# A change to a kernel

A Trainium2 kernel in raw Bass. Each change is traced through the code before it is run; then its result is given, and at the end why.

## The inputs

The reference program's inputs, by name, type and shape:

~~~text
x: float32 [4096, 64]
adj: float32 [4096, 4096]
L0_gnn_W: float32 [64, 64]
L0_gnn_b: float32 [64]
L1_gnn_W: float32 [64, 64]
L1_gnn_b: float32 [64]
L1_gnn_scale: float32 []
L1_gnn_Wq: float32 [64, 64]
L1_gnn_bq: float32 [64]
L1_gnn_scale_q: float32 []
L1_gnn_Wk: float32 [64, 64]
L1_gnn_bk: float32 [64]
L1_gnn_scale_k: float32 []
L1_gnn_att_bias: float32 []
L1_gnn_att_scale: float32 []
L2_gnn_weight: float32 [64, 64]
L2_gnn_bias: float32 [64]
L3_gnn_weight: float32 [64, 64]
L3_gnn_bias: float32 [64]
~~~

## The kernel

This version passes the check below. Parts that the changes do not touch are left out, as marked.

~~~python
import concourse.bass as bass
from concourse import mybir
from contextlib import ExitStack
F32 = mybir.dt.float32
BF16 = mybir.dt.bfloat16
F16 = mybir.dt.float16
U8 = mybir.dt.uint8
I16 = mybir.dt.int16
ALU = mybir.AluOpType
ACT = mybir.ActivationFunctionType
AX = mybir.AxisListType
N = 4096
D = 64
P = 128
T = N // P
BANK = 512
EPS = 1e-5
UNIT = 2 * BANK
HALF = N // 2
RING = 4
RING0 = 8
G = 2
TG = T // G
# ... lines 24 to 39 left out
ROT = 2
# ... lines 41 to 48 left out
         + [(S, p) for S in range(NS // 2, NS) for p in triangle1(S)])
NU = len(UNITS)
N0 = sum(p < T // 4 for S, p in UNITS)
HALVED = (4, 5, 6, 7)
# ... lines 53 to 58 stand in the diff
          54: ("agg2_copied", 4), 57: ("turned_out", 3), 58: ("z_out", 3)}
CAUGHT = 16
TANH_TOP = 7.90531110763549805
TANH_NUM = (-2.76076847742355e-16, 2.00018790482477e-13, -8.60467152213735e-11, 5.12229709037114e-08,
# ... lines 63 to 74 left out
    S, p = UNITS[n]
    return p >= 2 * S + 2 or S in HALVED and p == 2 * S
def images(n):
    S, p = UNITS[n]
    return range(0 if p >= 2 * S + 2 else ST // 2, ST)
def first_col(n):
    S, p = UNITS[n]
    return PAIR if S in HALVED and p == 2 * S + 1 else 0
# ... lines 83 to 94 left out
def graph_layers(nc, x, adj_t, codes, w0_t, b0, w1_t, b1, wq_t, bq, wk_t, bk, scalars, w2, b2, w3, b3, out):
    ctx = ExitStack()
    with ctx:
# ... lines 98 to 100 left out
        def sem(name):
            if name not in named:
                named[name] = ctx.enter_context(nc.semaphore(name))
            return named[name]
        ring = sb("ring", [P, RING, HALF])
        X = sb("X", [P, T, D])
        H = sb("H", [P, T, D])
        Y = sb("Y", [P, T, ROWS])
        TA = sb("TA", [P, N])
        TB = sb("TB", [P, N])
# ... lines 111 to 120 left out
        bias = sb("bias", [P, 6, D])
# ... lines 122 to 125 left out
        scal = sb("scal", [P, 5])
# ... lines 127 to 132 left out
        st = [sb(f"st{k}", [P, T]) for k in range(10)]
# ... lines 134 to 136 left out
        tri_above = sb("tri_above", [P, P], BF16)
        tri_rest = sb("tri_rest", [P, P], BF16)
        tm = {k: sb(f"time_{k}", [P, T]) for k in ("h", "q", "k")}
        agg_v, agg_y = sb("agg_v", [P, T]), sb("agg_y", [P, T])
        cen = nodes(slot(10))
        sqr = nodes(slot(11))
        def grp(ap, g):
            return ap[:, g * TG:(g + 1) * TG]
        def over_c(v, g):
            return grp(v, g).unsqueeze(2).broadcast_to([P, TG, D])
        def banks(a, b):
            return PS[:, a * BANK:b * BANK]
# ... lines 149 to 159 left out
        root, lnr = units_of(0, ROT), units_of(2, ROT)
# ... lines 161 to 182 left out
        def z_banks(n):
            return banks(4 + 2 * (n % ROT), 6 + 2 * (n % ROT))
# ... lines 185 to 193 left out
        def code_loaded(q):
            k, n = q % CODES, 16 * (q // CODES + 1)
            return (f"adj_loaded{k}", LOADS2(k) + n) if k < RING0 else (f"code_loaded{k}", n)
# ... lines 197 to 199 left out
                return Hflat[:, (k - 14) * UNIT:(k - 13) * UNIT].bitcast(BF16)
            k = (5, 6, 11, 18, 7, 19, 0, 1, 2, 3, 4, 16, 22, 17)[k]
            return work[:, k * UNIT:(k + 1) * UNIT].bitcast(BF16)
# ... lines 203 to 208 stand in the diff
        def S3(a, b, k):
            at = a // TG * HALF
            v = TB[:, at:at + 3 * HALF // 4].bitcast(BF16).rearrange("p (t s c) -> p t s c", t=TG, s=3)
            return v[:, a % TG:a % TG + b - a, k, :]
        def linear_out(q, last=False):
            a, b = GROUPS[q]
            bank = (1, 3 if last else 1, 2)[q]
            return PS[:, bank * BANK:bank * BANK + (b - a) * D].rearrange("p (t c) -> p t c", c=D)
        adj_tiles = adj_t.rearrange("(t p) n -> t p n", p=P)
        code_tiles = codes.rearrange("(t p) n -> t p n", p=P)
        x_nodes = x.rearrange("(t p) c -> p t c", p=P)
# ... lines 220 to 223 left out
        def ring0(k):
            return ring[:, k, :] if k < RING else slot(k - RING)
        BEFORE = {"h": 0, "q": G, "k": 2 * G}
        LOADS0 = 16 * (2 * T // RING0)
        LOADS1 = LOADS0 + 16 * (2 * T // RING)
        def LOADS2(k):
            return LOADS1 if k < RING else LOADS0
# ... lines 231 to 238 stand in the diff
                h, jt = divmod(s, T)
                return adj_tiles[jt, :, h * HALF:(h + 1) * HALF]
# ... lines 241 to 251 stand in the diff
                    sp.dma_start(wbd[wname][r * D:(r + 1) * D, r * D:(r + 1) * D], wsrc).then_inc(sem("weights_loaded"), 16)
            def free0(s):
                sp.wait_ge(sem("agg0_done"), s)
                sp.wait_ge(sem("deg_added"), s)
            for h in range(2):
                if h:
                    for k in range(RING0):
                        free0(h * T + k - RING0 + 1)
                        sp.dma_start(ring0(k), tile0(h, T - 1 - k)).then_inc(sem(f"adj_loaded{k}"), 16)
                with sp.Fori(1, T // RING0) as it:
                    for k in range(RING0):
                        jt = it * (-RING0) + (T - 1 - k)
                        free0(it * RING0 + (h * T + k - RING0 + 1))
                        sp.dma_start(ring0(k), tile0(h, jt)).then_inc(sem(f"adj_loaded{k}"), 16)
            for k in range(RING):
                sp.wait_ge(sem("agg0_done"), 2 * T - RING0 + k + 1)
                sp.wait_ge(sem("deg_added"), 2 * T - RING0 + k + 1)
                load(k, tile(k))
            for s in range(RING, 2 * T):
                sp.wait_ge(sem("prob_ready"), 2 * (s - RING + 1))
                load(s % RING, tile(s))
            for n in range(NU):
                S, p = UNITS[n]
                k = n % RING2
                if n >= RING2:
                    sp.wait_ge(sem("agg2_near"), n - RING2 + 1)
                    if mirrored(n - RING2):
                        sp.wait_ge(sem("agg2_far"), mirrors(n - RING2))
                elif k < RING:
                    sp.wait_ge(sem("prob_ready"), 2 * (2 * T - RING + k + 1))
                else:
                    sp.wait_ge(sem("flipped"), G)
                sp.dma_start(near(n).rearrange("p (q n) -> p q n", q=2),
# ... lines 285 to 290 left out
            for k in range(MADE):
                sp.wait_ge(sem(f"codes_stored{k}"), 2 * T // MADE * 16)
            def store(g):
                sp.wait_ge(sem("result_ready"), g + 1)
                sp.dma_start(grp(out_nodes, g), grp(X, g)).then_inc(sem("stored"), 16)
            def store_quarter(a):
                t = TG + a * TG // 2
                sp.wait_ge(sem("quarter_ready"), a + 1)
                sp.dma_start(out_nodes[:, t:t + TG // 2], X[:, t:t + TG // 2]).then_inc(sem("stored"), 16)
            for q in range(2 * T):
                h, t, _ = step_of(q)
                if q in (0, 4, 8, 12):
                    n = NU - RING2 + (0, 1, 3, 4)[q // 4]
                    sp.wait_ge(sem("agg2_near"), n + 1)
                    sp.wait_ge(sem("agg2_far"), mirrors(n))
                if q >= CODES:
                    sp.wait_ge(sem("pw_ready_a"), q - CODES + 1)
                    sp.wait_ge(sem("pw_ready_v"), q - CODES + 1)
# ... lines 309 to 313 left out
            sp.wait_ge(sem("stored"), 16 * 3)
        @block.gpsimd
        def _(pool):
            chain = [0]
            def link(ins):
                chain[0] += 1
                ins.then_inc(sem("pool_chain"), 1)
                pool.wait_ge(sem("pool_chain"), chain[0])
            for w in wbd.values():
                nc.gpsimd.memset(w[:, :], 0.0).then_inc(sem("wbd_zeroed"), 1)
            nc.gpsimd.memset(ones[:, :], 1.0).then_inc(sem("consts_ready"), 1)
            nc.gpsimd.memset(bones[:, :], 1.0).then_inc(sem("consts_ready"), 1)
# ... lines 326 to 328 left out
            nc.gpsimd.tensor_copy(identh[:, :], ident[:, :]).then_inc(sem("consts_ready"), 1)
            nc.gpsimd.tensor_copy(identb[:, :], ident[:, :]).then_inc(sem("consts_ready"), 1)
            link(nc.gpsimd.memset(tri_above[:, :], -1.0))
            link(nc.gpsimd.affine_select(out=tri_above[:, :], in_=tri_above[:, :], compare_op=ALU.is_ge, fill=0.0,
                                         base=0, pattern=[[-1, P]], channel_multiplier=1))
            nc.gpsimd.affine_select(out=tri_above[:, :], in_=tri_above[:, :], compare_op=ALU.not_equal, fill=float(MAX_NEIGH),
                                    base=0, pattern=[[-1, P]], channel_multiplier=1).then_inc(sem("consts_ready"), 1)
            link(nc.gpsimd.memset(tri_rest[:, :], -1.0))
            link(nc.gpsimd.affine_select(out=tri_rest[:, :], in_=tri_rest[:, :], compare_op=ALU.is_ge, fill=0.0,
                                         base=0, pattern=[[1, P]], channel_multiplier=-1))
# ... lines 339 to 345 stand in the diff
                    link(nc.gpsimd.memset(brow[:, :, :], 0.0))
                if n == 1:
                    link(nc.gpsimd.tensor_copy(bcut[0][:, :, :], bias[:, :, :]))
                if n == 2:
                    link(nc.gpsimd.tensor_tensor(brem[:, :, :], bias[:, :, :], bcut[0][:, :, :], ALU.subtract))
# ... lines 351 to 365 left out
            def add_x1(name, count):
                pool.wait_ge(sem(name), count)
                nc.gpsimd.tensor_tensor(grp(X, 1), grp(X, 1), grp(cen, 1), ALU.add).then_inc(sem("x1_added"), 1)
# ... lines 369 to 407 left out
            for g in range(G):
                pool.wait_ge(sem("parts3_ready"), len(GROUPS))
                pool.wait_ge(sem("biases_loaded"), 16 * 7)
# ... lines 411 to 413 left out
        def _(pe):
            mm = nc.tensor.matmul
# ... lines 416 to 421 left out
            def to_nodes_bank(rhs, at, dst, a, b=None):
                if b is not None:
                    bias_rows(b, dst + a)
                for q in range(4):
                    o = banks(dst + a, dst + a + 1).rearrange("p (r b c) -> p b r c", r=2, b=4)
                    ins = mm(o[:, q, :, :], TA[:, at + a * BANK + q * P:at + a * BANK + (q + 1) * P], rhs,
                             start=b is None, stop=True, skip_group_check=True)
                return ins
            def bias_rows(b, bank):
                return mm(banks(bank, bank + 1).rearrange("p (t c) -> p t c", c=D), bones[0:96, :],
                          brow[0:96, b:b + 1, :].broadcast_to([96, BANK // D, D]), start=True, stop=True)
            def flip(src, g, dst):
                for u in range(g * TG // 2, (g + 1) * TG // 2):
# ... lines 435 to 437 left out
            def linear(w, b, g, dst):
                for a in (2 * g, 2 * g + 1):
                    if b is not None:
                        bias_rows(b, dst + a)
                    for u in range(4 * a, 4 * a + 4):
                        ins = mm(PS[:, dst * BANK + u * P:dst * BANK + (u + 1) * P], TA[:, u * P:(u + 1) * P], w,
                                 start=b is None, stop=True, skip_group_check=True)
                return ins
# ... lines 446 to 455 stand in the diff
                              H[:, T - 1 - s % T, :], ring0(k)[:, c * BANK:(c + 1) * BANK], first)
                ins.then_inc(sem("agg0_done"), 1)
                for u in range(2):
                    if not first:
                        pe.wait_ge(sem("codes_made"), s * 2 + (u - 1))
                        counts((k - 1) % 4, u, tri_rest[:, :])
                    if u == 0:
                        pe.wait_ge(sem("mask_ready"), s + 1)
                    counts(k % 4, u, tri_above[:, :], first).then_inc(sem("counts_ready"), 1)
# ... lines 465 to 469 left out
            for h in range(2):
                if h:
                    pe.wait_ge(sem("codes_made"), 2 * T * h)
                for k in range(RING0):
                    tile0(h, h * T + k, k, (h * T // RING0 + 1) * 16, k == 0)
# ... lines 475 to 485 left out
            pe.wait_ge(sem("deg_added"), 2 * T)
# ... lines 487 to 489 left out
            for g in range(G):
                pe.wait_ge(sem("feats_ready_l1"), g + 1)
                flip(H, g, 0).then_inc(sem("flipped"), 1)
# ... lines 493 to 658 left out
            def through(q, w, b_row):
                a, b = GROUPS[q]
                bank = (1, 3 if b_row is None else 1, 2)[q]
# ... lines 662 to 666 left out
                ins.then_inc(sem("through"), 1)
# ... lines 668 to 762 left out
            def step3(q):
                h, t, first = step_of(q)
# ... lines 765 to 805 left out
        def _(act):
            def one(name, out_ap, in_ap, func, wait, **kw):
                act.wait_ge(sem(wait[0]), wait[1])
                nc.scalar.activation(out_ap, in_ap, func, **kw).then_inc(sem(name), 1)
            chain = [0]
            def power_of(name, dst, src, exponent, wait, before=0, groups=range(G)):
                for m, g in enumerate(groups):
                    act.wait_ge(sem(wait), before + m + 1)
                    nc.scalar.activation(grp(dst, g), grp(src, g), ACT.Ln).then_inc(sem("act_chain"), 1)
                for g in groups:
                    chain[0] += 1
                    act.wait_ge(sem("act_chain"), chain[0])
# ... lines 818 to 830 stand in the diff
                    if u == 0 and stored is not None:
                        act.wait_ge(sem(f"codes_stored{k}"), stored)
                    nc.scalar.activation(made[:, k, u * UNIT:(u + 1) * UNIT], PS[:, (4 + 2 * u) * BANK:(6 + 2 * u) * BANK],
                                         ACT.Relu).then_inc(sem("codes_made"), 1)
                act.wait_ge(sem("codes_made"), s * 2 + 2)
                act.dma_start(code_tiles[at, :, h * HALF:(h + 1) * HALF], made[:, k, :]).then_inc(sem(f"codes_stored{k}"), 16)
# ... lines 837 to 847 stand in the diff
                with act.Fori(1, T // MADE) as it:
                    for k in range(MADE):
                        make_code(h, it * MADE + (h * T + k), k, it * MADE + k, it * 16 + h * T // MADE * 16)
# ... lines 851 to 853 left out
            def lorentz_squares(tag, first, g):
                act.wait_ge(sem(f"lin_{tag}"), g + 1)
                z = z_of(first, g)
                if tag == "k":
                    act.wait_ge(sem("point_summed"), G + g + 1)
                nc.scalar.activation(grp(sqr, g)[:, :, 0:D - 1], z[:, :, 1:D], ACT.Square).then_inc(sem("point_sq"), 1)
                nc.scalar.activation(grp(tm[tag], g), z[:, :, 0], ACT.Exp, scale=-1.0).then_inc(sem("point_exp"), 1)
            def lorentz_root(tag):
                power_of("point_root", st[4], st[3], 0.5, "point_ratio", BEFORE[tag])
# ... lines 863 to 883 left out
            def sigm(s, u):
# ... lines 885 to 888 left out
                nc.scalar.activation(att[:, u, :], PS[:, (4 + 2 * u) * BANK:(6 + 2 * u) * BANK], ACT.Sigmoid,
                                     bias=att_sc[:, 2:3], scale=att_sc[:, 1:2]).then_inc(sem("att_ready"), 1)
            def root_of(name, wait, before, g):
                nc.scalar.preload_act_table_set("natural_log_exp_and_others")
                power_of(name, st[2], st[1], -0.5, wait, before, (g,))
            def rows_out(c, src, ready):
                one("zr_out", TB[:, c], src, ACT.Copy, ready)
            def first_half1(o):
                if o == 1:
                    one("sums_out1", TA[:, 0:UNIT], PS[:, 0:UNIT], ACT.Copy, ("agg1_done", 2 * T))
                if o == 4:
                    one("sup_sq", grp(sqr, 0), banks(0, 2).rearrange("p (t c) -> p t c", t=TG), ACT.Square, ("support_ready", 1))
# ... lines 901 to 909 stand in the diff
                    r = (o - 19) // 3
                    rows_out(slice(r * UNIT, (r + 1) * UNIT), PS[:, 0:UNIT], ("z_flipped", r + 1))
                if o == 25:
                    aux_right(0)
                if o == 28:
                    one("aux_l_out", aux_l[:, 0:UNIT], banks(0, 1).bitcast(BF16), ACT.Copy, ("aux_turned", 2))
            def aux_right(g):
                one("aux_r_out_a", aux_r[:, g * HALF:g * HALF + UNIT], banks(0, 1).bitcast(BF16), ACT.Copy, ("aux_turned", 2 * g + 1))
# ... lines 918 to 923 left out
            def second_half2(n):
                if n == 2:
                    one("sup_sq", grp(sqr, 1), banks(0, 2).rearrange("p (t c) -> p t c", t=TG), ACT.Square, ("support_ready", 2))
# ... lines 927 to 935 stand in the diff
                    r = FLIPS.index(n - 1)
                    rows_out(slice(HALF + r * UNIT, HALF + (r + 1) * UNIT), PS[:, 0:UNIT], ("z_flipped", 2 + r + 1))
                if n == AUX_R + 1:
                    aux_right(1)
                if n == AUX_L + 1:
                    one("aux_l_out", aux_l[:, UNIT:2 * UNIT], banks(3, 4).bitcast(BF16), ACT.Copy, ("aux_turned", 4))
            def square2(n):
                act.wait_ge(sem("z_ready"), n + 1)
                nc.scalar.activation(live(root[:, n % ROT, :], n), live(z_banks(n), n), ACT.Square).then_inc(sem("square_ready"), 1)
            def roots2(n):
# ... lines 946 to 948 left out
                nc.scalar.activation(live(lnr[:, n % ROT, :], n), live(root[:, n % ROT, :], n), ACT.Ln).then_inc(sem("lnr_ready"), 1)
# ... lines 950 to 956 left out
                nc.scalar.activation(live(sums(n), n), live(lnr[:, n % ROT, :], n), ACT.Exp, scale=0.5).then_inc(sem("root_ready"), 1)
                if n == 0:
                    square2(1)
                nc.scalar.activation(live(lnr[:, n % ROT, :], n), live(lnr[:, n % ROT, :], n), ACT.Exp, scale=-0.5).then_inc(sem("rin_ready"), 1)
            def arc2(n):
                act.wait_ge(sem("sum_ready"), n + 1)
                nc.scalar.activation(live(sums(n), n), live(sums(n), n), ACT.Ln).then_inc(sem("tau_ready"), 1)
            def nodes2_out(q):
                a, b = GROUPS[q]
                act.wait_ge(sem("agg2_nodes"), q + 1)
                for t in range(a, b, 7):
                    n = min(7, b - t)
                    nc.scalar.activation(Gn[:, t:t + n, :],
                                         PS[:, agg2_col(t):agg2_col(t) + n * (D + 1)].rearrange("p (t c) -> p t c", t=n),
                                         ACT.Copy).then_inc(sem("agg2_copied"), 1)
            def turned_out(q, k, bank=0):
                a, b = GROUPS[q]
                one("turned_out", TA[:, a * D:b * D], PS[:, bank * BANK:bank * BANK + (b - a) * D], ACT.Copy, ("turned", k))
            def z_out(q, k, scale=1.0, last=False):
                one("z_out", part(cen, q), linear_out(q, last), ACT.Copy, ("through", k), scale=scale)
# ... lines 977 to 983 stand in the diff
                one("part_b", S3(*GROUPS[q], 1), part(cen, q), ACT.Copy, ("rest_a", q + 1))
            def root_part(name, wait, before, q):
                act.wait_ge(sem(wait), before + 1)
                nc.scalar.activation(part(st[2], q), part(st[1], q), ACT.Ln).then_inc(sem("act_chain"), 1)
                chain[0] += 1
                act.wait_ge(sem("act_chain"), chain[0])
                nc.scalar.activation(part(st[2], q), part(st[2], q), ACT.Exp, scale=-0.5).then_inc(sem(name), 1)
            def last_passage2(n):
# ... lines 992 to 997 left out
                    v_square(0, 1)
                if n == 45:
                    root_part("v_root", "v_norm2", 0, 0)
# ... lines 1001 to 1007 stand in the diff
                    z_out(0, 2, W_SCALE)
                    part_a(0, 2)
                if n == 54:
# ... lines 1011 to 1019 left out
                if n == 61:
                    root_part("v_root", "v_norm2", 1, 1)
# ... lines 1022 to 1026 left out
                if 1 < n + 1 < NU:
                    square2(n + 1)
                arc2(n)
            def last_passage3(q):
# ... lines 1031 to 1037 stand in the diff
                    turned_out(1, 4, 3)
                if q == 10:
                    z_out(1, 4, W_SCALE, True)
                    part_a(1, 4)
# ... lines 1042 to 1046 left out
                    z_out(2, 5)
                    v_square(2, 5)
                if q == 19:
                    root_part("v_root", "v_norm2", 2, 2)
# ... lines 1051 to 1057 stand in the diff
                    one("part_a", S3(*GROUPS[2], 0), linear_out(2), ACT.Copy, ("through", 6), scale=W_SCALE)
                if q == 31:
                    part_b(2)
                if q == 56:
                    one("sums_out3_a", TA[:, 0:UNIT], PS[:, 4 * BANK:6 * BANK], ACT.Copy, ("agg3_done", 48))
            def power(q):
# ... lines 1064 to 1073 left out
                nc.scalar.activation(pw(q)[:, 0:UNIT].bitcast(I16), code(q)[:, 0:UNIT], ACT.Copy, scale=BF_STEP)\
# ... lines 1075 to 1078 left out
            one("sums_out3_a", TA[:, UNIT:UNIT + BANK], banks(6, 7), ACT.Copy, ("agg3_done", 2 * T))
        @block.vector
        def _(dve):
            V = nc.vector
            chain = [0]
            def link(ins):
# ... lines 1085 to 1091 stand in the diff
                chain[0] += 1
                last[g] = chain[0]
                ins.then_inc(sem("dve_chain"), 1)
            def rsqrt(name, v, root, before=0, groups=range(G)):
                for m, g in enumerate(groups):
                    dve.wait_ge(sem(name), before + m + 1)
                    chained(g, V.tensor_tensor(grp(st[9], g), grp(root, g), grp(root, g), ALU.mult))
                for g in groups:
                    hold(g)
                    chained(g, V.tensor_tensor(grp(st[9], g), grp(st[9], g), grp(v, g), ALU.mult))
                for g in groups:
                    hold(g)
                    chained(g, V.tensor_scalar(grp(st[9], g), grp(st[9], g), -0.5, 1.5, ALU.mult, ALU.add))
                for g in groups:
                    hold(g)
                    chained(g, V.tensor_tensor(grp(root, g), grp(root, g), grp(st[9], g), ALU.mult))
            def norm(L, done, dst=H):
                norm_stats(L, range(G))
                for g in range(G):
                    norm_out(g, done, dst)
            def norm_out(g, done, dst=H):
                hold(g)
                V.scalar_tensor_tensor(grp(dst, g)[:, :, 0:D], grp(cen, g), 0.0, over_c(st[2], g), ALU.max, ALU.mult)\
                 .then_inc(sem(done), 1)
            def norm_stats(L, groups):
                for g in groups:
                    if L >= 2 and g == 1:
                        dve.wait_ge(sem("x1_added"), L - 1)
                    else:
                        hold(g)
                    chained(g, V.reduce_sum(grp(st[0], g), grp(X, g), AX.X))
                for g in groups:
                    hold(g)
                    chained(g, V.tensor_scalar(grp(st[0], g), grp(st[0], g), -1.0 / D, None, ALU.mult))
                for g in groups:
# ... lines 1127 to 1202 stand in the diff
                    link(V.reciprocal(inv_top[:, :], top[:, :]))
# ... lines 1204 to 1210 stand in the diff
            dve.wait_ge(sem("agg0_done"), 2 * T)
            for g in range(G):
                norm_out(g, "feats_ready_l1")
            dve.wait_ge(sem("deg_summed"), 1)
            V.tensor_scalar(deg[:, :], PS[:, 7 * BANK:7 * BANK + T], 1e-8, None, ALU.max).then_inc(sem("deg_out"), 1)
            def lorentz_ratio(tag, scale, ssum, ssq):
                for g in range(G):
                    dve.wait_ge(sem("point_sq"), BEFORE[tag] + g + 1)
                    V.reduce_sum(grp(ssum, g), grp(sqr, g)[:, :, 0:D - 1], AX.X).then_inc(sem("point_summed"), 1)
                for g in range(G):
                    dve.wait_ge(sem("point_exp"), BEFORE[tag] + g + 1)
                    chained(g, V.tensor_scalar(grp(tm[tag], g), grp(tm[tag], g), 1e30, 1.0, ALU.min, ALU.add))
                for g in range(G):
                    hold(g)
                    chained(g, V.reciprocal(grp(tm[tag], g), grp(tm[tag], g)))
                for g in range(G):
                    hold(g)
                    chained(g, V.tensor_scalar(grp(tm[tag], g), grp(tm[tag], g), scale, 1.1, ALU.mult, ALU.add))
                for g in range(G):
                    dve.wait_ge(sem("point_summed"), BEFORE[tag] + g + 1)
                    chained(g, V.tensor_scalar(grp(ssum, g), grp(ssum, g), 1e-8, None, ALU.max))
# ... lines 1232 to 1274 left out
            V.tensor_scalar(att_sc[:, 2:3], att_sc[:, 0:1], scal[:, 3:4], None, ALU.add).then_inc(sem("att_scale_ready"), 1)
# ... lines 1276 to 1288 left out
            def support_norm(g):
                dve.wait_ge(sem("sup_sq"), g + 1)
                chained(g, V.reduce_sum(grp(st[0], g), grp(sqr, g)[:, :, 1:D], AX.X))
                hold(g)
                chained(g, V.tensor_tensor(grp(st[1], g), grp(st[0], g), grp(sqr, g)[:, :, 0], ALU.subtract))
                hold(g)
                chained(g, V.scalar_tensor_tensor(grp(st[2], g), grp(st[1], g), -1.0, grp(st[1], g), ALU.mult, ALU.max))
                hold(g)
                V.tensor_scalar(grp(st[1], g), grp(st[2], g), 1e-8, None, ALU.max).then_inc(sem("sup_inner"), 1)
            def support_point(g, z):
                rsqrt("sup_root", st[1], st[2], g, (g,))
                hold(g)
                V.tensor_tensor(grp(cen, g), z, over_c(st[2], g), ALU.mult).then_inc(sem("support_used"), 1)
            def mean2(g):
                chained(g, V.reduce_sum(grp(st[0], g), grp(X, g), AX.X))
                hold(g)
                chained(g, V.tensor_scalar(grp(st[0], g), grp(st[0], g), -1.0 / D, None, ALU.mult))
            def centre2(g):
# ... lines 1307 to 1318 stand in the diff
                chained(g, V.reduce_sum(grp(ysq, g), grp(sqr, g), AX.X))
                hold(g)
                chained(g, V.tensor_scalar(grp(ball, g), grp(ysq, g), -1.0, 1.0, ALU.mult, ALU.add))
            def signs2(g):
                hold(g)
                chained(g, V.tensor_scalar(grp(sgn, g), grp(ball, g), 0.0, 2.0, ALU.is_ge, ALU.mult))
                hold(g)
                chained(g, V.tensor_scalar(grp(sgn, g), grp(sgn, g), -1.0, None, ALU.add))
                chained(g, V.scalar_tensor_tensor(grp(iball, g), grp(ball, g), -1.0, grp(ball, g), ALU.mult, ALU.max))
                hold(g)
                chained(g, V.tensor_scalar(grp(iball, g), grp(iball, g), BALL_FLOOR, None, ALU.max))
                hold(g)
                chained(g, V.reciprocal(grp(iball, g), grp(iball, g)))
                hold(g)
                V.scalar_tensor_tensor(grp(Zn, g)[:, :, D], grp(ysq, g), 1.0, grp(iball, g), ALU.add, ALU.mult)\
                 .then_inc(sem("zn_parts"), 1)
            def rows2(g):
                dve.wait_ge(sem("zn_parts"), g + 1)
                V.tensor_tensor(grp(Zn, g)[:, :, 0:D], grp(Y, g)[:, :, 0:D], over_c(iball, g), ALU.mult)\
# ... lines 1338 to 1428 left out
            def tangent_sum(q):
                if q < 2:
                    dve.wait_ge(sem("ball_part"), q + 1)
                V.tensor_tensor(part(cen, q), part(cen, q), part(sqr, q), ALU.add).then_inc(sem("tan_ready"), 1)
            def length(q):
                dve.wait_ge(sem("v_sq"), q + 1)
                link(V.reduce_sum(part(st[0], q), part(sqr, q), AX.X))
                V.tensor_scalar(part(st[1], q), part(st[0], q), NORM2_FLOOR, None, ALU.max).then_inc(sem("v_norm2"), 1)
            def rsqrt_part(name, before, q):
                x, v, root = part(st[9], q), part(st[1], q), part(st[2], q)
                dve.wait_ge(sem(name), before + 1)
                link(V.tensor_tensor(x, root, root, ALU.mult))
                link(V.tensor_tensor(x, x, v, ALU.mult))
                link(V.tensor_scalar(x, x, -0.5, 1.5, ALU.mult, ALU.add))
                link(V.tensor_tensor(root, root, x, ALU.mult))
# ... lines 1444 to 1458 left out
            def length_root(q):
                rsqrt_part("v_root", q, q)
                link(V.tensor_tensor(part(st[3], q), part(st[1], q), part(st[2], q), ALU.mult))
            def tanh_end(q):
                x, p = part(st[3], q), part(st[6], q)
                link(V.tensor_scalar(x, x, TANH_TOP, None, ALU.min))
                link(V.scalar_tensor_tensor(p, p, TANH_NUM[6], x, ALU.add, ALU.mult))
                link(V.tensor_tensor(p, p, part(st[7], q), ALU.mult))
                link(V.tensor_tensor(part(st[2], q), part(st[2], q), p, ALU.mult))
            def step_v(q):
                link(V.tensor_tensor(part(cen, q), part(cen, q), over_part(st[2], q), ALU.mult))
            def step_x(q):
                link(V.tensor_tensor(part(X, q), part(X, q), part(cen, q), ALU.add))
            def mean3(q):
                link(V.reduce_sum(part(st[0], q), part(X, q), AX.X))
                link(V.tensor_scalar(part(st[0], q), part(st[0], q), -1.0 / D, None, ALU.mult))
# ... lines 1475 to 1485 stand in the diff
                dve.wait_ge(sem("part_a"), q + 1)
                V.tensor_tensor(part(cen, q), part(cen, q), S3(*GROUPS[q], 0), ALU.subtract).then_inc(sem("rest_a"), 1)
            def rest_b(q):
                dve.wait_ge(sem("part_b"), q + 1)
                V.tensor_tensor(S3(*GROUPS[q], 2), part(cen, q), S3(*GROUPS[q], 1), ALU.subtract).then_inc(sem("parts3_ready"), 1)
# ... lines 1491 to 1623 left out
            def last_passage3(q):
# ... lines 1625 to 1656 left out
                if q == 62:
                    dve.wait_ge(sem("agg3_nodes"), 1)
                    dve.wait_ge(sem("bias3_added"), 1)
                    V.tensor_tensor(grp(X, 0), grp(X, 0), z_of(0, 0), ALU.add).then_inc(sem("result_ready"), 1)
# ... lines 1661 to 1665 left out
            for a in range(2):
                t = TG + a * TG // 2
                dve.wait_ge(sem("agg3_nodes"), 2 + a)
                V.tensor_tensor(X[:, t:t + TG // 2], X[:, t:t + TG // 2],
                                banks(2 + a, 3 + a).rearrange("p (t c) -> p t c", c=D), ALU.add).then_inc(sem("quarter_ready"), 1)
# ... lines 1671 to 1700 left out
~~~

## The check

Each version is built for the chip and then run in the instruction-level simulator with its race detector on. The run must end, and the outputs must be finite and agree with the reference within bounds. A version can fail by a data race, a semaphore race, a deadlock, NaN or inf, wrong values, a read of memory that it has not written, or a refusal by the build. The simulator fills memory that was never written with NaN and refuses most reads of bytes that still belong to an earlier tile.

## Change 1, to the kernel above

~~~diff
--- before.py
+++ after.py
@@ -53,6 +53,7 @@
 FLIPS = (16, 18)
 AUX_R, AUX_L = 13, 14
 GROUPS = ((0, 8), (8, 16), (16, 32))
+PIECES = ((24, 32), (16, 24), (0, 16))
 COMPLETE = (36, 52, 72)
 COPIES = (2, 4, 7)
 VISITS = {38: ("agg2_copied", 2), 41: ("turned_out", 1), 42: ("z_out", 1), 51: ("turned_out", 2), 52: ("z_out", 2),
@@ -203,6 +204,12 @@
         def part(ap, q):
             a, b = GROUPS[q]
             return ap[:, a:b]
+        def piece(ap, n):
+            a, b = PIECES[n]
+            return ap[:, a:b]
+        def over_piece(v, n):
+            a, b = PIECES[n]
+            return piece(v, n).unsqueeze(2).broadcast_to([P, b - a, D])
         def over_part(v, q):
             a, b = GROUPS[q]
             return part(v, q).unsqueeze(2).broadcast_to([P, b - a, D])
@@ -231,8 +238,6 @@
         block = ctx.enter_context(nc.Block())
         @block.sync
         def _(sp):
-            for g in (1, 0):
-                sp.dma_start(grp(X, g), grp(x_nodes, g)).then_inc(sem(f"x_loaded{g}"), 16)
             def tile0(h, jt):
                 return adj_tiles[jt, :, h * HALF:(h + 1) * HALF]
             def tile(s):
@@ -241,11 +246,12 @@
             def load(k, src):
                 sp.dma_start(ring[:, k, :], src).then_inc(sem(f"adj_loaded{k}"), 16)
             for k in range(RING0):
+                if k < len(PIECES):
+                    sp.dma_start(piece(X, k), piece(x_nodes, k)).then_inc(sem(f"x_loaded{k}"), 16)
                 sp.dma_start(ring0(k), tile0(0, T - 1 - k)).then_inc(sem(f"adj_loaded{k}"), 16)
-                if k == 1:
-                    for n, bsrc in enumerate((b0, b1, bq, bk, b2, b3)):
-                        sp.dma_start(bias[:, n, :], bsrc.partition_broadcast(P)).then_inc(sem("biases_loaded"), 16)
-                    sp.dma_start(scal[:, :], scalars.partition_broadcast(P)).then_inc(sem("biases_loaded"), 16)
+            for n, bsrc in enumerate((b0, b1, bq, bk, b2, b3)):
+                sp.dma_start(bias[:, n, :], bsrc.partition_broadcast(P)).then_inc(sem("biases_loaded"), 16)
+            sp.dma_start(scal[:, :], scalars.partition_broadcast(P)).then_inc(sem("biases_loaded"), 16)
             for wname, wsrc in (("l0", w0_t), ("l1", w1_t), ("q", wq_t), ("k", wk_t), ("w2", w2), ("w3", w3)):
                 sp.wait_ge(sem("wbd_zeroed"), 6)
                 for r in range(2):
@@ -339,7 +345,6 @@
             nc.gpsimd.affine_select(out=tri_rest[:, :], in_=tri_rest[:, :], compare_op=ALU.not_equal,
                                     fill=-1.0 - MAX_NEIGH, base=0, pattern=[[-1, P]], channel_multiplier=1)\
               .then_inc(sem("consts_ready"), 1)
-            nc.gpsimd.memset(TB[:, :], 0.0).then_inc(sem("consts_ready"), 1)
             def bias_piece(n):
                 if n == 0:
                     pool.wait_ge(sem("biases_loaded"), 16 * 7)
@@ -446,10 +451,15 @@
             def copied_out(name, n=1):
                 pe.wait_ge(sem(f"{name}_a"), n)
                 pe.wait_ge(sem(f"{name}_v"), n)
+            def keep_at_work(bank):
+                mm(banks(bank, bank + 1), tri_rest[:, :], tri_above[:, :].unsqueeze(1).broadcast_to([P, BANK // P, P]),
+                   start=True, stop=True)
             pe.wait_ge(sem("consts_ready"), 6)
+            for _ in range(10):
+                keep_at_work(7)
             def tile0(h, s, k, loaded, first):
-                if first and h == 0 or s == TG:
-                    pe.wait_ge(sem("feats0_ready"), 1 + s // TG)
+                if s in (0, TG // 2, TG):
+                    pe.wait_ge(sem("feats0_ready"), 1 + s // (TG // 2))
                 pe.wait_ge(sem(f"adj_loaded{k}"), loaded)
                 for c in range(4):
                     ins = add(PS[D * (c % 2):D * (c % 2) + D, (2 * h + c // 2) * BANK:(2 * h + c // 2 + 1) * BANK],
@@ -818,13 +828,24 @@
                     nc.scalar.activation(grp(dst, g), grp(dst, g), ACT.Exp, scale=exponent).then_inc(sem(name), 1)
             def norm(L, groups=range(G)):
                 for g in groups:
-                    one("ln_sq", grp(sqr, g), grp(cen, g), ACT.Square, ("ln_centred", L * G + g + 1))
-                power_of("ln_sd", st[2], st[1], -0.5, "ln_var", L * G, groups)
+                    one("ln_sq", grp(sqr, g), grp(cen, g), ACT.Square, ("ln_centred", L * G + 1 + g + 1))
+                power_of("ln_sd", st[2], st[1], -0.5, "ln_var", L * G + 1, groups)
             nc.scalar.preload_act_table_set("natural_log_exp_and_others")
             def flipped_out(n, g):
                 one("flip_out", TA[:, g * UNIT:(g + 1) * UNIT], PS[:, g * UNIT:(g + 1) * UNIT], ACT.Copy, ("flipped", n * G + g + 1))
-            one("ln_sq", grp(sqr, 1), grp(cen, 1), ACT.Square, ("ln_centred", 1))
-            power_of("ln_sd", st[2], st[1], -0.5, "ln_var", 0, (1,))
+            def square_first(n):
+                one("ln_sq", piece(sqr, n), piece(cen, n), ACT.Square, ("ln_centred", n + 1))
+            def root_first(n):
+                act.wait_ge(sem("ln_var"), n + 1)
+                nc.scalar.activation(piece(st[2], n), piece(st[1], n), ACT.Ln).then_inc(sem("act_chain"), 1)
+                chain[0] += 1
+                act.wait_ge(sem("act_chain"), chain[0])
+                nc.scalar.activation(piece(st[2], n), piece(st[2], n), ACT.Exp, scale=-0.5).then_inc(sem("ln_sd"), 1)
+            square_first(0)
+            root_first(0)
+            square_first(1)
+            one("deg_added", TB[:, 0:HALF], ring0(0), ACT.Copy, ("adj_loaded0", 16))
+            root_first(1)
             def make_code(h, s, k, at, stored):
                 for u in range(2):
                     act.wait_ge(sem("counts_ready"), s * 2 + (u + 1))
@@ -837,11 +858,11 @@
             for h in range(2):
                 for k in range(MADE):
                     make_code(h, h * T + k, k, k, h * T // MADE * 16 if h else None)
-                    if not h and k == 0:
-                        one("ln_sq", grp(sqr, 0), grp(cen, 0), ACT.Square, ("ln_centred", 2))
-                    if not h and k == 1:
-                        power_of("ln_sd", st[2], st[1], -0.5, "ln_var", 1, (0,))
-                    if not h and k == 3:
+                    if not h and k == 2:
+                        square_first(2)
+                    if not h and k == 5:
+                        root_first(2)
+                    if not h and k == 6:
                         one("scales_ready", esc[:, :], scal[:, 0:3], ACT.Exp, ("biases_loaded", 16 * 7))
                     if h and k == 3:
                         one("sums_out0_a", TA[:, 0:UNIT], PS[:, 0:UNIT], ACT.Copy, ("agg0_done", T))
@@ -901,9 +922,9 @@
                 if o == 6:
                     root_of("sup_root", "sup_inner", 0, 0)
                 if o == 11:
-                    one("ln_sq", grp(sqr, 0), grp(cen, 0), ACT.Square, ("ln_centred", 2 * G + 1))
+                    one("ln_sq", grp(sqr, 0), grp(cen, 0), ACT.Square, ("ln_centred", 2 * G + 1 + 1))
                 if o == 12:
-                    root_of("ln_sd", "ln_var", 2 * G, 0)
+                    root_of("ln_sd", "ln_var", 2 * G + 1, 0)
                 if o == 14:
                     one("y_sq", grp(sqr, 0), grp(Y, 0)[:, :, 0:D], ACT.Square, ("feats2_ready", 1))
                 if o in (19, 22):
@@ -927,9 +948,9 @@
                 if n == 4:
                     power_of("sup_root", st[2], st[1], -0.5, "sup_inner", 1, (1,))
                 if n == 8:
-                    one("ln_sq", grp(sqr, 1), grp(cen, 1), ACT.Square, ("ln_centred", 2 * G + 2))
+                    one("ln_sq", grp(sqr, 1), grp(cen, 1), ACT.Square, ("ln_centred", 2 * G + 1 + 2))
                 if n == 9:
-                    power_of("ln_sd", st[2], st[1], -0.5, "ln_var", 2 * G + 1, (1,))
+                    power_of("ln_sd", st[2], st[1], -0.5, "ln_var", 2 * G + 1 + 1, (1,))
                 if n == 10:
                     one("y_sq", grp(sqr, 1), grp(Y, 1)[:, :, 0:D], ACT.Square, ("feats2_ready", 2))
                 if n - 1 in FLIPS:
@@ -977,7 +998,7 @@
             def v_square(q, k):
                 one("v_sq", part(sqr, q), part(cen, q), ACT.Square, ("z_out", k))
             def ln_square(q):
-                one("ln_sq", part(sqr, q), part(cen, q), ACT.Square, ("ln_centred", 3 * G + q + 1))
+                one("ln_sq", part(sqr, q), part(cen, q), ACT.Square, ("ln_centred", 3 * G + 1 + q + 1))
             def part_a(q, k):
                 one("part_a", S3(*GROUPS[q], 0), part(cen, q), ACT.Copy, ("z_out", k))
             def part_b(q):
@@ -1001,7 +1022,7 @@
                 if n == 50:
                     ln_square(0)
                 if n == 51:
-                    root_part("ln_sd", "ln_var", 3 * G, 0)
+                    root_part("ln_sd", "ln_var", 3 * G + 1, 0)
                 if n == 52:
                     turned_out(0, 2)
                 if n == 53:
@@ -1031,7 +1052,7 @@
                 if q == 1:
                     ln_square(1)
                 if q == 3:
-                    root_part("ln_sd", "ln_var", 3 * G + 1, 1)
+                    root_part("ln_sd", "ln_var", 3 * G + 1 + 1, 1)
                 if q == 7:
                     nodes2_out(2)
                 if q == 8:
@@ -1051,7 +1072,7 @@
                 if q == 26:
                     ln_square(2)
                 if q == 28:
-                    root_part("ln_sd", "ln_var", 3 * G + 2, 2)
+                    root_part("ln_sd", "ln_var", 3 * G + 1 + 2, 2)
                 if q == 29:
                     turned_out(2, 6)
                 if q == 30:
@@ -1085,7 +1106,7 @@
                 chain[0] += 1
                 ins.then_inc(sem("dve_chain"), 1)
                 dve.wait_ge(sem("dve_chain"), chain[0])
-            last = [0] * G
+            last = [0] * len(PIECES)
             def hold(g):
                 dve.wait_ge(sem("dve_chain"), last[g])
             def chained(g, ins):
@@ -1127,76 +1148,83 @@
                     hold(g)
                     V.tensor_tensor(grp(cen, g), grp(X, g), over_c(st[0], g), ALU.add).then_inc(sem("ln_centred"), 1)
                 for g in groups:
-                    dve.wait_ge(sem("ln_sq"), L * G + g + 1)
+                    dve.wait_ge(sem("ln_sq"), L * G + 1 + g + 1)
                     chained(g, V.reduce_sum(grp(st[1], g), grp(sqr, g), AX.X))
                 for g in groups:
                     hold(g)
                     V.tensor_scalar(grp(st[1], g), grp(st[1], g), 1.0 / D, EPS, ALU.mult, ALU.add)\
                      .then_inc(sem("ln_var"), 1)
-                rsqrt("ln_sd", st[1], st[2], L * G, groups)
+                rsqrt("ln_sd", st[1], st[2], L * G + 1, groups)
             def copy_out(name, dst, src, ready):
                 dve.wait_ge(sem(ready[0]), ready[1])
                 V.tensor_copy(dst, src).then_inc(sem(name), 1)
-            def sums_first(g):
-                dve.wait_ge(sem(f"x_loaded{g}"), 16)
-                chained(g, V.reduce_sum(grp(st[0], g), grp(X, g), AX.X))
-            def means_first(g):
-                hold(g)
-                chained(g, V.tensor_scalar(grp(st[0], g), grp(st[0], g), -1.0 / D, None, ALU.mult))
-            def centre_first(g):
-                hold(g)
-                V.tensor_tensor(grp(cen, g), grp(X, g), over_c(st[0], g), ALU.add).then_inc(sem("ln_centred"), 1)
-            def spread_first(g):
-                dve.wait_ge(sem("ln_sq"), 2 - g)
-                chained(g, V.reduce_sum(grp(st[1], g), grp(sqr, g), AX.X))
-                hold(g)
-                V.tensor_scalar(grp(st[1], g), grp(st[1], g), 1.0 / D, EPS, ALU.mult, ALU.add)\
-                 .then_inc(sem("ln_var"), 1)
-            def feats_first(g):
-                rsqrt("ln_sd", st[1], st[2], 1 - g, (g,))
-                norm_out(g, "feats0_ready")
+            def sums_first(n):
+                dve.wait_ge(sem(f"x_loaded{n}"), 16)
+                chained(n, V.reduce_sum(piece(st[0], n), piece(X, n), AX.X))
+                hold(n)
+                chained(n, V.tensor_scalar(piece(st[0], n), piece(st[0], n), -1.0 / D, None, ALU.mult))
+            def centre_first(n):
+                hold(n)
+                V.tensor_tensor(piece(cen, n), piece(X, n), over_piece(st[0], n), ALU.add).then_inc(sem("ln_centred"), 1)
+            def spread_first(n):
+                dve.wait_ge(sem("ln_sq"), n + 1)
+                chained(n, V.reduce_sum(piece(st[1], n), piece(sqr, n), AX.X))
+                hold(n)
+                V.tensor_scalar(piece(st[1], n), piece(st[1], n), 1.0 / D, EPS, ALU.mult, ALU.add).then_inc(sem("ln_var"), 1)
+            def feats_first(n):
+                x, root = piece(st[9], n), piece(st[2], n)
+                dve.wait_ge(sem("ln_sd"), n + 1)
+                chained(n, V.tensor_tensor(x, root, root, ALU.mult))
+                hold(n)
+                chained(n, V.tensor_tensor(x, x, piece(st[1], n), ALU.mult))
+                hold(n)
+                chained(n, V.tensor_scalar(x, x, -0.5, 1.5, ALU.mult, ALU.add))
+                hold(n)
+                chained(n, V.tensor_tensor(root, root, x, ALU.mult))
+                hold(n)
+                V.scalar_tensor_tensor(piece(H, n)[:, :, 0:D], piece(cen, n), 0.0, over_piece(st[2], n), ALU.max, ALU.mult)\
+                 .then_inc(sem("feats0_ready"), 1)
+            sums_first(0)
+            centre_first(0)
             sums_first(1)
-            means_first(1)
+            spread_first(0)
             centre_first(1)
-            sums_first(0)
-            means_first(0)
-            spread_first(1)
-            feats_first(1)
+            feats_first(0)
             def update0(g):
                 dve.wait_ge(sem("z0_ready"), g + 1)
                 chained(g, V.scalar_tensor_tensor(grp(X, g), z_of(0, g), 0.0, grp(X, g), ALU.max, ALU.add))
-            dve.wait_ge(sem("consts_ready"), 7)
             def mask0(s, k, loaded, first):
                 dve.wait_ge(sem(f"adj_loaded{k}"), loaded)
                 if not first:
                     dve.wait_ge(sem("counts_ready"), s * 2 - 4)
                 V.tensor_scalar(mask[:, k % 4, :], ring0(k), 0.0, None, ALU.not_equal).then_inc(sem("mask_ready"), 1)
             def degree0(h, s, k):
-                if not (isinstance(s, int) and s == 0):
+                if not isinstance(s, int) or s not in (0, T):
                     dve.wait_ge(sem("deg_added"), s)
-                V.tensor_tensor(TB[:, h * HALF:(h + 1) * HALF], TB[:, h * HALF:(h + 1) * HALF], ring0(k), ALU.add)\
-                 .then_inc(sem("deg_added"), 1)
-            def tile0(h, s, k, loaded, first):
-                mask0(s, k, loaded, first)
-                degree0(h, s, k)
+                    V.tensor_tensor(TB[:, h * HALF:(h + 1) * HALF], TB[:, h * HALF:(h + 1) * HALF], ring0(k), ALU.add)\
+                     .then_inc(sem("deg_added"), 1)
+                elif s:
+                    V.tensor_copy(TB[:, h * HALF:(h + 1) * HALF], ring0(k)).then_inc(sem("deg_added"), 1)
             mask0(0, 0, 16, True)
             mask0(1, 1, 16, True)
-            centre_first(0)
+            spread_first(1)
             mask0(2, 2, 16, True)
-            degree0(0, 0, 0)
-            spread_first(0)
+            feats_first(1)
             mask0(3, 3, 16, True)
             degree0(0, 1, 1)
-            feats_first(0)
+            sums_first(2)
+            centre_first(2)
             for k in range(4, RING0):
                 mask0(k, k, 16, False)
                 degree0(0, k - 2, k - 2)
-            for k in range(RING0 - 2, RING0):
-                degree0(0, k, k)
+                if k == 5:
+                    spread_first(2)
+            feats_first(2)
             for h in range(2):
                 if h:
                     for k in range(RING0):
-                        tile0(h, h * T + k, k, (h * T // RING0 + 1) * 16, False)
+                        mask0(T + k, k, (T // RING0 + 1) * 16, False)
+                        degree0(int(k >= 2), T + k - 2, (k - 2) % RING0)
                     update0(0)
                     dve.wait_ge(sem("scales_ready"), 1)
                     link(V.tensor_scalar(top[:, :], esc[:, :], 1.1, 1.0 / HALVES_TOP, ALU.add, ALU.mult))
@@ -1204,7 +1232,10 @@
                     link(V.tensor_scalar(half_top[:, :], inv_top[:, :], 0.5, None, ALU.mult))
                 with dve.Fori(1, T // RING0) as it:
                     for k in range(RING0):
-                        tile0(h, it * RING0 + (h * T + k), k, it * 16 + (h * T // RING0 + 1) * 16, False)
+                        mask0(it * RING0 + (h * T + k), k, it * 16 + (h * T // RING0 + 1) * 16, False)
+                        degree0(h, it * RING0 + (h * T + k - 2), (k - 2) % RING0)
+            for k in (RING0 - 2, RING0 - 1):
+                degree0(1, 2 * T - RING0 + k, k)
             copy_out("sums_out0_v", TA[:, UNIT:2 * UNIT], PS[:, UNIT:2 * UNIT], ("agg0_done", 2 * T))
             update0(1)
             norm_stats(1, range(G))
@@ -1307,12 +1338,12 @@
                 hold(g)
                 V.tensor_tensor(grp(cen, g), grp(X, g), over_c(st[0], g), ALU.add).then_inc(sem("ln_centred"), 1)
             def spread2(g):
-                dve.wait_ge(sem("ln_sq"), 2 * G + g + 1)
+                dve.wait_ge(sem("ln_sq"), 2 * G + 1 + g + 1)
                 chained(g, V.reduce_sum(grp(st[1], g), grp(sqr, g), AX.X))
                 hold(g)
                 V.tensor_scalar(grp(st[1], g), grp(st[1], g), 1.0 / D, EPS, ALU.mult, ALU.add).then_inc(sem("ln_var"), 1)
             def feats2(g):
-                rsqrt("ln_sd", st[1], st[2], 2 * G + g, (g,))
+                rsqrt("ln_sd", st[1], st[2], 2 * G + 1 + g, (g,))
                 norm_out(g, "feats2_ready", Y)
             def ball2(g):
                 dve.wait_ge(sem("y_sq"), g + 1)
@@ -1475,11 +1506,11 @@
             def centre3(q):
                 V.tensor_tensor(part(cen, q), part(X, q), over_part(st[0], q), ALU.add).then_inc(sem("ln_centred"), 1)
             def spread3(q):
-                dve.wait_ge(sem("ln_sq"), 3 * G + q + 1)
+                dve.wait_ge(sem("ln_sq"), 3 * G + 1 + q + 1)
                 link(V.reduce_sum(part(st[1], q), part(sqr, q), AX.X))
                 V.tensor_scalar(part(st[1], q), part(st[1], q), 1.0 / D, EPS, ALU.mult, ALU.add).then_inc(sem("ln_var"), 1)
             def feats3(q):
-                rsqrt_part("ln_sd", 3 * G + q, q)
+                rsqrt_part("ln_sd", 3 * G + 1 + q, q)
                 V.scalar_tensor_tensor(part(cen, q), part(cen, q), 0.0, over_part(st[2], q), ALU.max, ALU.mult)\
                  .then_inc(sem("feats_ready_l3"), 1)
             def rest_a(q):
~~~

### Trace

1. Hunks in order.
- PIECES (24,32), (16,24), (0,16), with `piece` and `over_piece`.
- Sync: X loads become three, on `x_loaded0..2`, interleaved with the adjacency loads. Bias loads move after all eight.
- Pool: the `TB` memset and its `consts_ready` increment go.
- PE: ten `keep_at_work(7)` matmuls into bank 7; `feats0_ready` waits at s = 0, 8, 16.
- ACT: first norm in pieces. A Copy of `ring0(0)` to `TB[:, 0:HALF]` increments `deg_added`. Placement moves to k = 2, 5, 6.
- All later `ln_*` counts rise by 1.
- DVE: `last` has three entries, first norm in pieces, degree adds trail masks by two tiles, tile T is a `tensor_copy`, two adds trail the loops.

2. X loads. `sums_first(n)` waits `x_loaded{n}` ≥ 16 and reads `piece(X, n)`, which the load of that name wrote. The pieces cover tiles 0..31 exactly once. `update0` comes later on DVE, after all three waits, so the moved load is met by a wait.

3. `consts_ready`. Visible increments are `ones`, `bones`, `identh`, `identb`, `tri_above` and `tri_rest`: six. PE waits for 6, so all six are in before `keep_at_work` reads both triangles. DVE's wait for 7 leaves with the memset. Other waiters in omitted lines cannot be checked.

4. `keep_at_work`. Output is 512 fp32 columns, exactly one bank, with bf16 operands and 4·128 moving columns. Is a flat output against a 3-D moving operand legal? `to_nodes_bank` already pairs a 3-D output with a 2-D moving operand, so shapes need not be identical. Bank 7 next receives counts for u = 1, whose first call passes `first`. MATMULs complete in program order per the Trainium skill on TensorE. ACT reads banks 6-7 only after `counts_ready`. No conflict shows.

5. LayerNorm counts. The first norm gives three increments each of `ln_centred`, `ln_sq`, `ln_var` and `ln_sd`. Layer 1, g = 0 waits L*G + 1 + g + 1 = 4 and g = 1 waits 5. Layer 2 waits 2G+1+1 = 6 and 7; layer 3 waits 3G+1+q+1 = 8, 9, 10. Producers and consumers move together.

6. Early progress. DVE: `sums_first(0)`, `centre_first(0)`, `sums_first(1)`, `spread_first(0)` (needs `ln_sq` 1), `centre_first(1)`, `feats_first(0)`. ACT: `square_first(0)`, `root_first(0)`, `square_first(1)`, the Copy, `root_first(1)`. These advance without a cycle. `square_first(2)` follows code 2. `root_first(2)` follows code 5, which needs mask 5, issued before `spread_first(2)`. `feats_first(2)` then waits `ln_sd` 3. This asks MADE to be at least 7; its definition is left out, so that stays unresolved.

7. s = 0..7 read H tiles 31..24, piece 0; s = 8..15 read 23..16, piece 1; s = 16..31 read piece 2. The waits 1, 2, 3 match the pieces. The loop that calls middle tiles is left out.

8. Degree counting. ACT's Copy makes `deg_added` 1. `degree0(0, 1, 1)` waits 1 and makes 2. k = 4..7 treat s = 2..5. Fori it = 1, k = 0 treats s = 8-2 = 6, slot 6; it = 3, k = 7 treats 29. In h = 1, k = 0 and 1 treat 30 and 31 into the first half. k = 2 is s = 32: a copy of slot 0 to the second half, count 33. k = 3 waits 33. The last trip ends at s = 61, and the trailing pair adds 62 and 63, giving 64. `TB` is fully initialised without the memset: its first half by ACT, its second by the s = 32 copy.

9. Does the delay deadlock the ring? Tile 39 needs `free0(32)`. `deg_added` 32 comes from s = 31, after mask 33, and tile 33 needs only `free0(26)`. It closes with room.

10. Who releases a ring slot? Tile s enters slot s % 8 after `agg0_done` ≥ s-7 and `deg_added` ≥ s-7. A slot has three kinds of reader: PE aggregation, the degree step and the mask step. Neither semaphore counts masks directly. Formerly each degree add stood behind its own mask on the FIFO DVE, so `deg_added` covered the mask too. For s ≥ 1 this remains: `degree0(0, 1, 1)` follows `mask0(1, 1, 16, True)`, and later adds trail masks by two.

11. Tile 0 differs. Its degree increment now comes from ACT: `one("deg_added", TB[:, 0:HALF], ring0(0), ACT.Copy, ("adj_loaded0", 16))`. That needs only the load, no mask. Tile 8 goes into slot 0 at it = 1, k = 0: `free0(8 + 0 - 8 + 1)`, which waits `agg0_done` ≥ 1 and `deg_added` ≥ 1.

12. Could `agg0_done` 1 imply mask 0? PE tile 0 waits `feats0_ready` ≥ 1 and `adj_loaded0` ≥ 16, then issues the aggregation and `ins.then_inc(sem("agg0_done"), 1)`. The `mask_ready` wait stands below, in the u loop. `feats0_ready` 1 is raised by `feats_first(0)`, which DVE issues before `mask0(0, 0, 16, True)`. So it does not cover the mask either.

13. Could another sync wait cover it? Between the initial loads and the Fori stand bias loads and `wbd_zeroed` ≥ 6, raised by Pool. `free0(1)` is the first slot release. Nothing there depends on `mask_ready` or `counts_ready`. Thus DVE's read of `ring[:, 0, :]` for mask 0 and the DMA write of tile 8 into the same bytes have no order. The earlier DMAs queued on sync supply no DVE order.

14. Slot 1: `free0(2)` needs `deg_added` 2, raised on DVE behind masks 0 and 1. In the second half, tile 32's copy is a DVE instruction behind its mask. The gap is limited to slot 0's first reuse.

15. Weighing. Counts, piece coverage and `TB` initialisation hold in the printed lines. ACT's `deg_added` took over a release that had also stood for DVE's mask read. Even if timing lets the mask finish first, nothing orders the pair, which a race detector should report. The expected first failure is a data race on ring slot 0. MADE remains a lesser, unseen risk.

Verdict before the run: it fails with a data race (chance of passing: 8 in 100).

### Result

The version failed with a data race.

~~~text
RaceCondition: Single-core race (core 0)
WRITE(ring) without proper synchronization with prior op READ(ring) which is DVE instruction #14, but this WRITE is only synchronized with DVE instructions through #13. The current op is SDMA packets on HWDGE queue of SP (qSPDynamicHW) engines 0,1,2,3,4,5,6,7,8,9,10,11,12,13,14,15 (#30 on engine 0).
Prior Instruction I-8709 : DVE TensorScalarPtr wait:S[adj_loaded0]>=16 out=[dt.bfloat16@work_set+16384:[[49152, 128], [1, 2048]]] in=[dt.float32@ring_set:[[8192, 128], [1, 2048]], 0] op0=AluOpType.not_equal reverse0=False op1=AluOpType.bypass reverse1=False apply_transpose=False is_tensor_scalar_addr=False is_scalar_tensor_tensor=False is_tensor_tensor_scan=False negate_second_output=False  update:S[mask_ready]++1
Current Instruction I-107 :  SP DMACopy out=[dt.float32@ring_set:[[8192, 128], [1, 2048]], R64[SP_bcreg0_lo:SP_bcreg0_hi]] in=[dt.float32@in_adj_t_set:R[SP_tmp_105][[4096, 128], [1, 2048]], R64[SP_bcreg0_lo:SP_bcreg0_hi]] queue=qSPDynamicHW mode=Copy oob_is_err=True cce_op=AluOpType.bypass single_packet=False ant_dge_precooked=True  update:S[adj_loaded0]+=16
~~~

## Trying a fix

Steps 10 to 13 found this fault. READ(ring), DVE instruction #14, is `mask0(0, 0, 16, True)`, updating `mask_ready`; the WRITE is SP's tile 8 load into slot 0, synchronized only through #13. ACT's `deg_added` increment must follow that mask read.

~~~diff
--- before.py
+++ after.py
@@ -845,4 +845,5 @@
             root_first(0)
             square_first(1)
+            act.wait_ge(sem("mask_ready"), 1)
             one("deg_added", TB[:, 0:HALF], ring0(0), ACT.Copy, ("adj_loaded0", 16))
             root_first(1)
~~~

`deg_added` 1 now follows `mask_ready` 1, so `free0(1)` covers both readers of slot 0. No cycle arises: mask 0 needs `ln_sq` 1 and `ln_sd` 1, both raised earlier on ACT, while `square_first(1)` precedes the new wait and `root_first(1)` is needed only afterwards. Later masks increment in DVE order after the counted one. MADE below 7 or a conflict in left-out lines could still fail, but the printed counts agree. Chance of passing: 88 in 100.

The patched version passed the check.

The run confirms that the new order removes the race and builds no deadlock in the simulator; it was not run on a chip. The patch cures the fault. It gives up the overlap of ACT's copy with mask 0, and `root_first(1)` queues behind that wait, though its own wait for `ln_var` 2 already stood behind mask 0 through `spread_first(1)`. The forecast's "must follow" is too strict: `free0` could instead wait on `mask_ready`. The forecast's "both readers of slot 0" miscounts: PE aggregation, DVE's mask and ACT's copy make three.

## Why change 1 failed

The rule is the checker's, from the message: a write must be ordered after each earlier read of the bytes that it overwrites. Before the change, `degree0(0, 0, 0)` stood behind mask 0 on DVE, so `deg_added` covered that read.

A chip is exposed too: the Trainium skill's overview calls unsynchronised access by independent engines a real hazard. Mask 0 could read tile 8's values. How often was not measured.

The trace in hindsight. The trace's verdict was right, for the right cause. Steps 11 to 13 decided it.

Step 6 has one false number. On `root_first(2)` and `feats_first(2)` it says "This asks MADE to be at least 7"; `root_first(2)` sits at k == 5, so 6 suffices there, and 7 is what `scales_ready` at k == 6 needs. The patched version keeps both placements, which settles that doubt for the simulator.

The step 3 doubt about unseen `consts_ready` waiters and the step 4 operand and bank 7 questions rested partly on left-out lines. The pass closes them for the checker only. No second fault showed.

To carry over. When a change moves the instruction that raises a buffer-release semaphore to another engine, list every reader of the slot that the old engine's program order covered, the first trip included. Each needs an ordered path to the refill, which several readers may share.
